# A change to a kernel

A Trainium2 kernel in raw Bass. Each change is traced through the code before it is run; then its result is given, and at the end why.

## The inputs

The reference program's inputs, by name, type and shape:

~~~text
x: float32 [16, 64, 128]
ctx_1024: float32 [16, 64, 128]
mask_BxS2_bk0: bool [16, 64]
L0_attn_x_proj_mu: float32 [128]
L0_attn_xl_w1: float32 [32, 128]
L0_attn_xl_w2: float32 [160, 32]
L0_attn_xl_b2: float32 [160]
L0_attn_x_out_w: float32 [128, 160]
L0_attn_x_bias: float32 [5, 128]
L0_attn_r_w: float32 [64, 128]
L0_attn_w_w1: float32 [64, 128]
L0_attn_w_w2: float32 [64, 64]
L0_attn_w_b: float32 [64]
L0_attn_k_w: float32 [64, 128]
L0_attn_v_w: float32 [128, 128]
L0_attn_g_w: float32 [128, 128]
L0_attn_bonus: float32 [4, 16]
L0_attn_gn_weight: float32 [128]
L0_attn_gn_bias: float32 [128]
L0_attn_o_w: float32 [128, 128]
L0_xattn_W_Q: float32 [128, 128]
L0_xattn_b_Q: float32 [128]
L0_xattn_W_K: float32 [128, 128]
L0_xattn_b_K: float32 [128]
L0_xattn_W_V: float32 [128, 128]
L0_xattn_b_V: float32 [128]
L0_xattn_W_O: float32 [128, 128]
L0_xattn_b_O: float32 [128]
L0_ffn_router_w1: float32 [128, 128]
L0_ffn_router_w2: float32 [128, 16]
L0_ffn_w1: float32 [16, 128, 256]
L0_ffn_w2: float32 [16, 128, 256]
L0_ffn_w3: float32 [16, 256, 128]
~~~

## The kernel

This version passes the check below. Parts that the changes do not touch are left out, as marked.

~~~python
from contextlib import ExitStack
import concourse.bass as bass
from concourse import mybir
F32 = mybir.dt.float32
BF16 = mybir.dt.bfloat16
U8 = mybir.dt.uint8
U32 = mybir.dt.uint32
F32R = mybir.dt.float32r
ALU = mybir.AluOpType
ACT = mybir.ActivationFunctionType
AX_X = mybir.AxisListType.X
P = 128
B, S, D = 16, 64, 128
NPAIR = B // 2
HP = NPAIR // 2
HT = HP * P
NH, DK, DV = 4, 16, 32
XH, XD = 16, 8
R = 32
E, DFF, CAP = 16, 256, 32
EG = 4
EPS = 1e-5
MASKED = -1e30
KRING = 2
WRING = 4
ROWS = [0, 1]
GATHER = [(0, 0), (1, 0), (0, 1), (1, 1)]
GBANK = [2, 3, 4, 5]
GACT = [4] * (NPAIR // 2) + [3] * (NPAIR // 2)
AFTER = [dict(oT=6, proj=7, x2T=6, hr=7, lg=6), dict(oT=4, proj=5, x2T=4, hr=5, lg=7)]
TAIL = [dict(o=0, oT=2, proj=3, x1T=2, q=0), dict(o=7, oT=6, proj=7, x1T=6, q=7)]
TURN = [5] * 13 + [0, 1, 2]
LEVELS = [1, 2, 4, 8, 16, 32]
def decoder_kernel(nc, ap, cols, out):
    with ExitStack() as ctx:
        def sb(name, shape, dt=F32):
            return ctx.enter_context(nc.sbuf_tensor(name, shape, dt))
        def sem(name):
            return ctx.enter_context(nc.semaphore(name))
        def sbuf(stack):
            return lambda name, shape, dt=F32: stack.enter_context(nc.sbuf_tensor(name, shape, dt))
        wb = sb("wb", [P, ap["wb"].shape[1]])
        cb = sb("cb", [P, ap["cb"].shape[1]], BF16)
        minus_half = sb("minus_half", [P, HP * NH])
        res = sb("res", [P, 2, HP, D])
        stats = sb("stats", [P, 2, HP, 6])
        mv = sb("mv", [P, 2, HP, 2])
# ... lines 48 to 57 left out
        with ExitStack() as attention:
# ... lines 59 to 69 left out
            topi = sa("topi", [P, 2, CAP], U32)
            tsum = sa("tsum", [P, 2])
            dwgt = sa("dwgt", [P, 2, E, CAP])
            wa = sa("wa", [P, ap["wa"].shape[1]])
            key_mask = sa("key_mask", [2, NPAIR, S], U8)
            mask_row = sa("mask_row", [2, NPAIR, S], BF16)
            bqs = sa("bqs", [P, 2])
# ... lines 77 to 123 left out
        xh = sb("xh", [P, E, B, CAP], F32R)
        xl = sb("xl", [P, E, B, CAP], F32R)
        wh = sb("wh", [P, 3, 3, DFF], F32R)
        wl = sb("wl", [P, 3, 3, DFF], F32R)
        def const(name):
            pack, rows, at, n = cols[name]
            return {"wa": wa, "wb": wb, "cb": cb}[pack][0:rows, at:at + n]
        ident = const("ident")
        ps = ctx.enter_context(nc.psum_tensor("ps", [P, 8, 512], F32))
        def bank(hf, i):
            return ps[:, 4 * hf + i, :]
        ld_x, ld_wa, ld_xtm, ld_ctx, ld_wb = sem("ld_x"), sem("ld_wa"), sem("ld_xtm"), sem("ld_ctx"), sem("ld_wb")
        ld_c, ld_e = sem("ld_c"), [sem(f"ld_e{q}") for q in range(2)]
        stored = sem("stored")
        dve_chain, pool_chain, act_chain = sem("dve_chain"), sem("pool_chain"), sem("act_chain")
        names = """zeroed delta_done lerp_done low1_mm low1_done mix_mm mixA_done mixB_done x2_mm muls_done shifted
            r_mm k_mm w1_mm wlow_done w2_mm expw_done tot_ready v_mm g_mm v_done gate_t_done gate_done
            kbonus_done kmix_done kdecay_done rx_ready lvl_mm att_done upd_r upd_k upd_t o_mm gcen_done gsq_done gvar_done
            grstd_done ghalf_done gw_done gb_done gcw_done gout_done oT_mm oT_done proj_mm veps_done rstd_done x1_done x1b_done x1T_mm x1T_done
            kv_mm kc_done vhead_done khead_done const_done q_mm qdiag_done s_mm scen_done smax_done prob_done pT_mm
            pT_done pv_mm oatt_done x2_done x2T_mm x2T_done hr_mm th_done hr_done lg_mm lmax_done lexp_done top_done
            didx_done dwgt_done row_mm pick_done xg_mm xg_done col_mm pcol_done eq_done place_done
            gate_mm wh_done wl_done hh_done hl_done x2h_done x2l_done y_act xg_act xg_dve up_mm sg_done hid_done y_mm yT_done yTT_mm y_done moe_mm moeT_done fin_mm x3_done""".split()
        s = {n: sem(n) for n in names}
        block = ctx.enter_context(nc.Block())
        @block.sync
        def _(sp):
            sp.dma_start(xT[:].rearrange("p b s -> p (b s)"), ap["xT"]).then_inc(ld_x, 16)
            sp.dma_start(ctxT[:].rearrange("p a b s -> p (a b s)"), ap["ctxT"]).then_inc(ld_ctx, 16)
            sp.dma_start(wb[:], ap["wb"]).then_inc(ld_wb, 16)
            sp.dma_start(cb[:], ap["cb"]).then_inc(ld_c, 16)
            sp.dma_start(key_mask[:], ap["key_mask"]).then_inc(ld_c, 16)
            sp.dma_start(x_tm[:], ap["x"].rearrange("(n a) s d -> (a s) n d", a=2)).then_inc(ld_xtm, 16)
            for k in range(E // 2):
                if 2 * k >= WRING:
                    sp.wait_ge(s["wl_done"], 2 * k - WRING + 2)
                at = 2 * k % WRING
                sp.dma_start(ew[:, at:at + 2].rearrange("p e w f -> p (e w f)"), ap["ew"][:, 2 * k * 3 * DFF:(2 * k + 2) * 3 * DFF]).then_inc(ld_e[k % 2], 16)
            for hf in range(2):
                sp.wait_ge(s["x3_done"], hf + 1)
                sp.dma_start(out[8 * hf:8 * hf + 8].rearrange("(n a) s d -> (a s) n d", a=2), x3[:, hf]).then_inc(stored, 16)
            sp.wait_ge(stored, 32)
        @block.tensor
        def _(pe):
            pe.wait_ge(ld_wa, 16)
            for hf in range(2):
                pe.wait_ge(s["lerp_done"], hf + 1)
                pe.matmul(bank(hf, 0)[0:R, :], const("xl_w1T"), lerp[:, hf, :], start=True, stop=True).then_inc(s["low1_mm"], 1)
            for hf in range(2):
                pe.wait_ge(s["low1_done"], hf + 1)
                pe.matmul(bank(hf, 1), const("xl_w2T")[:, 0:P], low1[:, hf, :], start=True, stop=True).then_inc(s["mix_mm"], 1)
                pe.matmul(bank(hf, 2)[0:R, :], const("xl_w2T")[:, P:], low1[:, hf, :], start=True, stop=True).then_inc(s["mix_mm"], 1)
            slot = [0, 3, 1, 2, 0]
            for n in range(5):
                for hf in range(2):
                    if n == 0:
                        pe.wait_ge(s["mixA_done"], hf + 1)
                    if n == 3:
                        pe.wait_ge(s["mixB_done"], hf + 1)
                    if n == 4:
                        pe.wait_ge(s["muls_done"], hf + 1)
                    if n < 4:
                        pe.matmul(bank(hf, slot[n]), const("xout")[:, n * D:(n + 1) * D], mixA[:, hf, :],
                                  start=True, stop=True).then_inc(s["x2_mm"], 1)
                    else:
                        pe.matmul(bank(hf, slot[n]), const("xout4"), mixB[:, hf, :], start=True, stop=True).then_inc(s["x2_mm"], 1)
            def split(n, hf, w, b, at):
                src = shiftd[:, hf, n, :].rearrange("p (n a s) -> p a n s", a=2, s=S)
                for par in range(2):
                    mm = pe.matmul(bank(hf, b)[64 * par:64 * par + 64, at:at + HP * S], w, src[:, par],
                                   start=True, stop=True)
                return mm
            for hf in range(2):
                pe.wait_ge(s["shifted"], hf + 1)
                pe.wait_ge(s["muls_done"], 2 + hf + 1)
                split(0, hf, const("r_wT"), 3, 0).then_inc(s["r_mm"], 1)
            for hf in range(2):
                pe.wait_ge(s["shifted"], 2 + hf + 1)
                pe.wait_ge(s["muls_done"], 4 + hf + 1)
                pe.matmul(bank(hf, 1)[0:64, :], const("w_w1T"), shiftd[:, hf, 1, :], start=True, stop=True).then_inc(s["w1_mm"], 1)
            for hf in range(2):
                pe.wait_ge(s["shifted"], 4 + hf + 1)
                pe.wait_ge(s["rx_ready"], hf + 1)
                split(2, hf, const("k_wT"), 3, HP * S).then_inc(s["k_mm"], 1)
            for hf in range(2):
# ... lines 209 to 212 left out
                                   start=True, stop=True)
                mm.then_inc(s["w2_mm"], 1)
            for hf in range(2):
                pe.wait_ge(s["shifted"], 6 + hf + 1)
                pe.wait_ge(s["muls_done"], 6 + hf + 1)
                for n in range(HP):
                    mm = pe.matmul(bank(hf, 2)[:, n * D:(n + 1) * D], shiftd[:, hf, 3, n * P:(n + 1) * P], const("v_wT"),
                                   start=True, stop=True)
                mm.then_inc(s["v_mm"], 1)
            for hf in range(2):
                pe.wait_ge(s["shifted"], 8 + hf + 1)
                for n in range(HP):
                    mm = pe.matmul(bank(hf, 0)[:, n * D:(n + 1) * D], shiftd[:, hf, 4, n * P:(n + 1) * P], const("g_wT"),
                                   start=True, stop=True)
                mm.then_inc(s["g_mm"], 1)
            pe.wait_ge(ld_ctx, 16)
            pe.wait_ge(ld_wb, 16)
            for hf in range(2):
                pe.wait_ge(s["expw_done"], hf + 1)
# ... lines 232 to 273 left out
            def transposes(b, src, signal):
                for q in range(HP):
                    mm = pe.transpose(ps[:, b, q * P:(q + 1) * P], src[:, q, :], ident)
                mm.then_inc(s[signal], 1)
            def project(hf, b, w):
                for q in range(HP):
                    mm = pe.matmul(ps[:, b, q * P:(q + 1) * P], oT[:, hf, q * P:(q + 1) * P], w, start=True, stop=True)
                mm.then_inc(s["proj_mm"], 1)
# ... lines 282 to 300 left out
            def scores(i):
                q, g = i // 2, i % 2
                if i % NPAIR == 0:
                    pe.wait_ge(s["qdiag_done"], i // NPAIR + 1)
                if g == 0:
                    pe.wait_ge(s["khead_done"], q + 1)
                if i >= 2:
                    pe.wait_ge(s["scen_done"], i - 1)
                pe.matmul(ps[:, i % 2, :], qdiag[:, g, q, :], khead[:, g, q % KRING], start=True, stop=False)
                pe.matmul(ps[:, i % 2, :], const("parsel"), mask_row[:, q, None, :].broadcast_to([2, 8, S]),
                          start=False, stop=True).then_inc(s["s_mm"], 1)
            def weigh(i):
                q, g = i // 2, i % 2
                if i >= 2:
                    pe.wait_ge(s["pT_done"], i - 1)
                pe.wait_ge(s["prob_done"], i + 1)
                for c in range(4):
                    mm = pe.transpose(ps[:, 2 + i % 2, c * P:(c + 1) * P], prob[:, i % 2, c * P:(c + 1) * P], ident)
                mm.then_inc(s["pT_mm"], 1)
            def values(i):
                q, g = i // 2, i % 2
                pe.wait_ge(s["pT_done"], i + 1)
                if q >= 2 and g == 0:
                    pe.wait_ge(s["oatt_done"], q - 1)
                o = ps[:, 4 + q % 2, 0:288].rearrange("p (a c x) -> p a c x", a=2, c=8)
                for c in range(4):
                    mm = pe.matmul(o[:, :, 4 * g + c, :], probT[:, i % 2, c, :],
                                   vhead[:, q, :, 4 * g + c].rearrange("p a h x -> p a (h x)"), start=True, stop=True)
                mm.then_inc(s["pv_mm"], 1)
            def turn_outputs(hf):
                pe.wait_ge(s["oatt_done"], HP * hf + HP)
                transposes(AFTER[hf]["oT"], oatt[:, HP * hf:HP * hf + HP].rearrange("p n h d -> p n (h d)"), "oT_mm")
            def project_outputs(hf):
                pe.wait_ge(s["oT_done"], 2 + hf + 1)
                project(hf, AFTER[hf]["proj"], const("W_O"))
            def turn_x2(hf):
                pe.wait_ge(s["x2_done"], hf + 1)
                transposes(AFTER[hf]["x2T"], x2[:, hf], "x2T_mm")
            def router_hidden(hf):
                pe.wait_ge(s["x2T_done"], hf + 1)
                pe.matmul(ps[:, AFTER[hf]["hr"], :], const("router_w1"), xTn[:, hf, :], start=True, stop=True).then_inc(s["hr_mm"], 1)
            def router_logits(hf):
                pe.wait_ge(s["hr_done"], hf + 1)
                for b in range(8):
                    mm = pe.matmul(ps[:, AFTER[hf]["lg"], 0:S], const("router_w2")[:, (7 - b) * E:(7 - b) * E + P], hr[:, hf, b * S:(b + 1) * S],
                                   start=(b == 0), stop=(b == 7))
                mm.then_inc(s["lg_mm"], 1)
# ... lines 348 to 367 left out
            def columns(hf):
                pe.wait_ge(s["lexp_done"], hf + 1)
                pe.wait_ge(s["dwgt_done"], hf + 1)
                b = AFTER[hf]["lg"]
                for eg in range(4):
                    pe.matmul(ps[:, b, 128 + eg * 8:136 + eg * 8], didx[:, hf, EG * eg:EG * eg + EG, :].rearrange("p e j -> p (e j)"),
                              const("bsel8b"), start=True, stop=True)
                    mm = pe.matmul(ps[:, b, 192 + eg * 8:200 + eg * 8], dwgt[:, hf, EG * eg:EG * eg + EG, :].rearrange("p e j -> p (e j)"),
                                   const("bsel8"), start=True, stop=True)
                mm.then_inc(s["col_mm"], 1)
            def row(q):
                if q % HP == 0:
                    pe.wait_ge(s["didx_done"], q // HP + 1)
                if q >= 2:
                    pe.wait_ge(s["pick_done"], q - 1)
                pe.matmul(ps[:, ROWS[q % 2], :], const("bsel")[:, (q % HP) * P:(q % HP + 1) * P],
                          didx[:, q // HP].rearrange("p e j -> p (e j)"), start=True, stop=True).then_inc(s["row_mm"], 1)
# ... lines 385 to 420 left out
            def three(out_ps, w_at, rhs_h, rhs_l, first, last):
                w_h, w_l = wh[:, w_at[0], w_at[1], w_at[2]], wl[:, w_at[0], w_at[1], w_at[2]]
                pe.matmul(out_ps, w_h, rhs_h, start=first, stop=False)
                pe.matmul(out_ps, w_h, rhs_l, start=False, stop=False)
                return pe.matmul(out_ps, w_l, rhs_h, start=False, stop=last)
            def up(e):
                pe.wait_ge(s["wl_done"], e + 1)
                for f in range(2):
                    fs = slice(f * P, (f + 1) * P)
                    r_h, r_l = (x[:, e].rearrange("p b j -> p (b j)") for x in (xh, xl))
                    if e >= 1:
                        pe.wait_ge(s["sg_done"], 2 * (e - 1) + f + 1)
                    three(ps[:, 2 * f, :], (e % 3, 0, fs), r_h, r_l, True, True).then_inc(s["gate_mm"], 1)
                    if e >= 1:
                        pe.wait_ge(s["hid_done"], 2 * (e - 1) + f + 1)
                    three(ps[:, 2 * f + 1, :], (e % 3, 1, fs), r_h, r_l, True, True).then_inc(s["up_mm"], 1)
            def down(e):
                if e >= 1:
                    pe.wait_ge(s["yT_done"], e)
                for f in range(2):
                    pe.wait_ge(s["hl_done"], 2 * e + f + 1)
                    mm = three(ps[:, 4, :], (e % 3, 2, slice(f * P, (f + 1) * P)), hid_h[:, e % 2, f, :], hid_l[:, e % 2, f, :], f == 0, f == 1)
                mm.then_inc(s["y_mm"], 1)
            def turn(k):
                eg, t = k // 4, k % 4
                pe.wait_ge(s["yT_done"], EG * eg + EG)
                if 1 <= k <= 12:
                    pe.wait_ge(s["y_done"], k)
                for b in range(4):
                    mm = pe.transpose(ps[:, TURN[k], b * P:(b + 1) * P],
                                      yT[:, eg % 2, 4 * t + b].rearrange("p e j -> p (e j)"), ident)
                mm.then_inc(s["yTT_mm"], 1)
            def put(k):
                eg, t = k // 4, k % 4
                if k < 12:
                    pe.wait_ge(s["y_done"], k + 1)
                elif k % 2 == 0:
                    pe.wait_ge(s["y_done"], 13 + (k - 12) // 2)
                else:
                    pe.wait_ge(s["y_act"], 1 + (k - 12) // 2)
                if k % 2 == 0:
                    pe.wait_ge(s["place_done"], k // 2 + 1)
                for b in range(4):
                    bb = 4 * t + b
                    mm = pe.matmul(ps[:, 6 + bb // 8, (bb % 8) * S:(bb % 8 + 1) * S], y[:, k % 4, b, :], place[:, eg, bb, :],
                                   start=(eg == 0 and bb % 8 == 0), stop=(eg == 3), skip_group_check=True)
                mm.then_inc(s["moe_mm"], 1)
# ... lines 468 to 484 left out
        def _(pool):
            done = [0]
            def link(ins):
                done[0] += 1
                ins.then_inc(pool_chain, 1)
                pool.wait_ge(pool_chain, done[0])
            pool.wait_ge(ld_x, 16)
            link(pool.tensor_tensor(delta[:, :, 1:S], xT[:, :, 0:S - 1], xT[:, :, 1:S], ALU.subtract))
            pool.tensor_scalar(delta[:, :, 0:1], xT[:, :, 0:1], -1.0, None, ALU.mult).then_inc(s["delta_done"], 1)
            for t in (kbonus, kdecay):
                pool.memset(t[:], 0.0).then_inc(s["zeroed"], 1)
            pool.memset(minus_half[:], -0.5).then_inc(s["const_done"], 1)
            xh = xT[:].rearrange("p (f b) s -> p f (b s)", f=2)
            for n in range(5):
                for hf in range(2):
                    pool.wait_ge(s["muls_done"], 2 * n + hf + 1)
                    pool.tensor_tensor(shiftd[:, hf, n, :], shiftd[:, hf, n, :], xh[:, hf, :], ALU.add).then_inc(s["shifted"], 1)
            pool.memset(vhead[:], 0.0).then_inc(s["zeroed"], 1)
            pool.wait_ge(s["zeroed"], 3)
            for hh in range(2):
                link(pool.memset(vhead[64 * hh:64 * hh + 64, :, :, :, hh, XD:XD + 1].rearrange("p n a c x -> p (n a c) x"), 1.0))
            pool.wait_ge(s["g_mm"], 2)
            pool.memset(qdiag[:], 0.0).then_inc(s["zeroed"], 1)
            pool.wait_ge(s["kdecay_done"], 2)
            for lv in range(5):
                n = LEVELS[lv]
                for hf in range(2):
# ... lines 512 to 519 left out
                    tot = total[lv][:, hf].rearrange("p g (b two) -> p g b two", two=2)
                    pool.tensor_tensor(total[lv + 1][:, hf], tot[:, :, :, 0], tot[:, :, :, 1], ALU.mult).then_inc(s["upd_t"], 1)
                    pool.wait_ge(s["upd_t"], 2 * lv + hf + 1)
                    for par in range(2):
# ... lines 524 to 530 left out
            pool.wait_ge(s["upd_k"], 10)
            pool.wait_ge(ld_wb, 16)
            for hf in range(2):
                half_gate = gate_t[:, hf].rearrange("p (q d) -> p q d", d=D)
                pool.wait_ge(s["ghalf_done"], hf + 1)
                pool.tensor_tensor(gate[:, hf].rearrange("p (q d) -> p q d", d=D), half_gate,
                                   const("gnw")[:, None, :].broadcast_to([P, HP, D]), ALU.mult).then_inc(s["gw_done"], 1)
                pool.wait_ge(s["gw_done"], hf + 1)
                pool.tensor_tensor(half_gate, half_gate, const("gnb")[:, None, :].broadcast_to([P, HP, D]), ALU.mult).then_inc(s["gb_done"], 1)
            for hf in range(2):
                if hf == 0:
# ... lines 542 to 544 left out
            def inverse_deviation(k, hf):
                pool.wait_ge(s["veps_done"], 2 * k + hf + 1)
                pool.tensor_tensor(rstd[:, hf], veps[:, hf], minus_half[:, 0:HP], ALU.pow).then_inc(s["rstd_done"], 1)
            for hf in range(2):
                pool.wait_ge(s["kc_done"], hf + 1)
                for q in range(HP):
                    if hf == 0 and q == KRING:
                        for h2 in range(2):
                            inverse_deviation(0, h2)
                        for h2 in range(2):
                            pool.wait_ge(s["x1T_mm"], h2 + 1)
                            pool.tensor_tensor(x1[:, h2], x1[:, h2], const("b_O")[:, None, :].broadcast_to([P, HP, D]), ALU.add).then_inc(s["x1b_done"], 1)
                    if HP * hf + q >= KRING:
                        pool.wait_ge(s["s_mm"], 2 * (HP * hf + q - KRING) + 2)
# ... lines 559 to 562 left out
            for hf in range(2):
                inverse_deviation(1, hf)
                pool.wait_ge(s["x2h_done"], hf + 1)
                pool.tensor_tensor(x2l[:, hf], x2[:, hf], x2h[:, hf].bitcast(F32), ALU.subtract).then_inc(s["x2l_done"], 1)
            def rest_of_weights(e):
                pool.wait_ge(s["wh_done"], e + 1)
                pool.tensor_tensor(wl[:, e % 3], ew[:, e % WRING], wh[:, e % 3].bitcast(F32), ALU.subtract).then_inc(s["wl_done"], 1)
            for e in range(E):
                rest_of_weights(e)
                if 2 <= e < 10:
                    eg, hf = (e - 2) // 2, e % 2
                    pool.wait_ge(s["eq_done"], e - 1)
                    pl = place[:, eg, 8 * hf:8 * hf + 8, :]
                    pool.tensor_tensor(pl, pl, pcol[:, hf, 1, eg, :, None].broadcast_to([P, 8, S]), ALU.mult).then_inc(s["place_done"], 1)
            for hf in range(2):
                inverse_deviation(2, hf)
        @block.scalar
        def _(act):
            done = [0]
            def link(ins):
                done[0] += 1
                ins.then_inc(act_chain, 1)
                act.wait_ge(act_chain, done[0])
            act.dma_start(wa[:], ap["wa"]).then_inc(ld_wa, 16)
            act.wait_ge(ld_wa, 16)
            for hf in range(2):
                act.wait_ge(s["low1_mm"], hf + 1)
                act.activation(low1[:, hf, :], bank(hf, 0)[0:R, :], ACT.Tanh).then_inc(s["low1_done"], 1)
            for hf in range(2):
                act.wait_ge(s["mix_mm"], 2 * hf + 1)
                act.activation(mixA[:, hf, :], bank(hf, 1), ACT.Tanh, bias=const("xl_b2")).then_inc(s["mixA_done"], 1)
                act.wait_ge(s["mix_mm"], 2 * hf + 2)
                act.activation(mixB[:, hf, :], bank(hf, 2)[0:R, :], ACT.Tanh, bias=const("xl_b24")).then_inc(s["mixB_done"], 1)
            for hf in range(2):
                act.wait_ge(s["w1_mm"], hf + 1)
                act.activation(wlow[:, hf, :], bank(hf, 1)[0:64, :], ACT.Tanh).then_inc(s["wlow_done"], 1)
            for hf in range(2):
                act.wait_ge(s["k_mm"], hf + 1)
                if hf == 0:
                    act.wait_ge(s["zeroed"], 2)
                kps = bank(hf, 3)[:, HP * S:].rearrange("p (q s) -> p q s", s=S)
                for par in range(2):
# ... lines 605 to 612 left out
            for hf in range(2):
                act.wait_ge(s["w2_mm"], hf + 1)
                act.activation(expw[:, hf, :], bank(hf, 1)[:, 0:HP * S], ACT.Exp, bias=const("w_b")).then_inc(s["expw_done"], 1)
                act.wait_ge(s["expw_done"], hf + 1)
                for h in range(NH):
# ... lines 618 to 620 left out
            for hf in range(2):
                act.wait_ge(s["v_mm"], hf + 1)
                act.activation(v_tm[:, hf].rearrange("p q d -> p (q d)"), bank(hf, 2), ACT.Copy).then_inc(s["v_done"], 1)
            for hf in range(2):
                act.wait_ge(s["g_mm"], hf + 1)
                act.activation(gate_t[:, hf, :], bank(hf, 0), ACT.Tanh, scale=0.5).then_inc(s["gate_t_done"], 1)
            for hf in range(2):
                act.wait_ge(s["lvl_mm"], hf + 1)
# ... lines 629 to 634 left out
            for hf in range(2):
                act.wait_ge(s["gate_done"], hf + 1)
                act.activation(gate_t[:, hf, :], gate[:, hf, :], ACT.Copy, scale=0.5).then_inc(s["ghalf_done"], 1)
            act.wait_ge(ld_wb, 16)
            for hf in range(2):
                act.wait_ge(s["kv_mm"], hf + 1)
# ... lines 641 to 650 left out
            def copy_T(dst, hf, b, mm_sem, k, done_sem):
                act.wait_ge(s[mm_sem], k)
                act.activation(dst[:, hf, :], ps[:, b, :], ACT.Copy).then_inc(s[done_sem], 1)
# ... lines 654 to 659 left out
            def queries(hf):
                act.wait_ge(s["q_mm"], hf + 1)
                for g in range(2):
                    for par in range(2):
                        rows = slice(64 * par, 64 * par + 64)
                        mm = act.activation(qdiag[rows, g, HP * hf:HP * hf + HP, 64 * par:64 * par + 64],
                                            ps[rows, TAIL[hf]["q"], 256 * g:256 * g + 256].rearrange("p (q s) -> p q s", s=S),
                                            ACT.Identity, bias=bqs[rows, g:g + 1], scale=XD ** -0.5)
                mm.then_inc(s["qdiag_done"], 1)
# ... lines 669 to 685 left out
            def router_tanh(hf):
                act.wait_ge(s["hr_mm"], hf + 1)
                act.activation(hr[:, hf, :], ps[:, AFTER[hf]["hr"], :], ACT.Tanh, scale=0.5).then_inc(s["th_done"], 1)
            def round_x2(hf):
                act.wait_ge(s["x2_done"], hf + 1)
                act.activation(x2h[:, hf], x2[:, hf], ACT.Copy).then_inc(s["x2h_done"], 1)
            def router_exp(hf):
                act.wait_ge(s["lmax_done"], hf + 1)
                act.activation(lexp[:, hf, :], ps[:, AFTER[hf]["lg"], 0:S], ACT.Exp, bias=lmax[:, hf:hf + 1], scale=0.5,
                               accum_out=lsum[:, hf:hf + 1]).then_inc(s["lexp_done"], 1)
            def round_weights(e):
                act.wait_ge(ld_e[e // 2 % 2], 16 * (e // 4 + 1))
                if e >= 3:
                    act.wait_ge(s["y_mm"], e - 2)
                act.activation(wh[:, e % 3], ew[:, e % WRING], ACT.Copy).then_inc(s["wh_done"], 1)
            def gathered(q):
                for k in range(GACT[q]):
                    par, part = GATHER[k]
                    act.wait_ge(s["xg_mm"], 4 * q + k + 1)
                    act.activation((xh, xl)[part][:, :, 2 * q + par, :], ps[:, GBANK[k], :].rearrange("p (e j) -> p e j", e=E),
                                   ACT.Copy).then_inc(s["xg_act"], 1)
# ... lines 707 to 750 left out
        def _(dve):
            done = [0]
            def link(ins):
                done[0] += 1
                ins.then_inc(dve_chain, 1)
                dve.wait_ge(dve_chain, done[0])
            dve.wait_ge(ld_wa, 16)
            dve.wait_ge(s["delta_done"], 1)
            dve.wait_ge(pool_chain, 1)
            xh = xT[:].rearrange("p (f b) s -> p f (b s)", f=2)
            dh = delta[:].rearrange("p (f b) s -> p f (b s)", f=2)
            for hf in range(2):
                dve.scalar_tensor_tensor(lerp[:, hf, :], dh[:, hf], const("mu"), xh[:, hf], ALU.mult, ALU.add).then_inc(s["lerp_done"], 1)
            link(dve.memset(attT[:], 0.0))
            dve.wait_ge(ld_c, 32)
            link(dve.tensor_scalar(mask_row[:], key_mask[:], MASKED, None, ALU.mult))
            slot = [0, 3, 1, 2, 0]
            for n in range(5):
                for hf in range(2):
                    dve.wait_ge(s["x2_mm"], 2 * n + hf + 1)
                    dve.scalar_tensor_tensor(shiftd[:, hf, n, :], bank(hf, slot[n]), const("x_bias")[:, n:n + 1], dh[:, hf],
                                             ALU.add, ALU.mult).then_inc(s["muls_done"], 1)
            for hf in range(2):
                dve.wait_ge(s["r_mm"], hf + 1)
                rps = bank(hf, 3)[:, 0:HP * S].rearrange("p (q s) -> p q s", s=S)
                dve.tensor_tensor(rdecay[:, hf].rearrange("p (q h) s -> p q h s", h=NH), rps[:, :, None, :].broadcast_to([P, HP, NH, S]),
                                  const("hm4")[:, None, :, None].broadcast_to([P, HP, NH, S]), ALU.mult).then_inc(s["rx_ready"], 1)
            for hf in range(2):
                dve.wait_ge(s["gate_t_done"], hf + 1)
                dve.scalar_tensor_tensor(gate[:, hf, :], gate_t[:, hf, :], 1.0, bank(hf, 0), ALU.add, ALU.mult).then_inc(s["gate_done"], 1)
            dve.wait_ge(ld_wb, 16)
            masks = const("masks").bitcast(U32).rearrange("p (l n) -> p l n", l=7)
            for step in range(7):
                n = LEVELS[max(step - 1, 0)]
                for hf in range(2):
# ... lines 786 to 790 left out
                    if 1 <= step <= 5:
# ... lines 792 to 799 left out
                        tt = total[lv][:, hf].rearrange("p g (b two) -> p g b two", two=2)[:, :, :, 0]
                        dve.tensor_tensor(rd, rd, tt[:, :, :, None].broadcast_to([P, HP * NH, S // (2 * n), n]), ALU.mult).then_inc(s["upd_r"], 1)
            dve.wait_ge(ld_wb, 16)
            dve.wait_ge(pool_chain, 3)
            for hf in range(2):
                dve.wait_ge(s["kv_mm"], 2 + hf + 1)
                for hh in range(2):
# ... lines 807 to 811 left out
            for hf in range(2):
# ... lines 813 to 815 left out
                link(dve.tensor_scalar(gsum[:, hf], gsum[:, hf], 1.0 / DV, None, ALU.mult))
                dve.tensor_tensor(gcen[:, hf], o, gsum[:, hf, :, None].broadcast_to([P, HP * NH, DV]), ALU.subtract).then_inc(s["gcen_done"], 1)
            for hf in range(2):
                dve.wait_ge(s["gsq_done"], hf + 1)
                link(dve.reduce_sum(gvar[:, hf], gsq[:, hf], AX_X))
                dve.tensor_scalar(gvar[:, hf], gvar[:, hf], 1.0 / DV, EPS, ALU.mult, ALU.add).then_inc(s["gvar_done"], 1)
            for hf in range(2):
                dve.wait_ge(s["gw_done"], hf + 1)
                gc = gcen[:, hf].rearrange("p g v -> p (g v)")
                dve.tensor_tensor(gc, gc, gate[:, hf, :], ALU.mult).then_inc(s["gcw_done"], 1)
            for hf in range(2):
                dve.wait_ge(s["grstd_done"], hf + 1)
# ... lines 828 to 831 left out
                g2 = gout[:, hf].rearrange("p q d -> p (q d)")
                dve.tensor_tensor(g2, g2, gate_t[:, hf, :], ALU.add).then_inc(s["gout_done"], 1)
            def residual(hf, b, other):
                link(dve.tensor_tensor(res[:, hf], ps[:, b].rearrange("p (q d) -> p q d", q=HP), other, ALU.add))
                for q in range(HP):
                    mm = dve.bn_stats(stats[:, hf, q, :], res[:, hf, q, :])
                link(mm)
                for q in range(HP):
                    mm = dve.bn_aggr(mv[:, hf, q, :], stats[:, hf, q, :])
                link(mm)
                dve.tensor_scalar(veps[:, hf], mv[:, hf, :, 1], EPS, None, ALU.add).then_inc(s["veps_done"], 1)
            def normalise(k, hf, dst, signal):
                dve.wait_ge(s["rstd_done"], 2 * k + hf + 1)
                for q in range(HP):
                    mm = dve.tensor_scalar(dst[:, hf, q, :], res[:, hf, q, :], mv[:, hf, q, 0:1], rstd[:, hf, q:q + 1],
                                           ALU.subtract, ALU.mult)
                mm.then_inc(s[signal], 1)
            dve.wait_ge(ld_xtm, 16)
            for hf in range(2):
                dve.wait_ge(s["proj_mm"], hf + 1)
# ... lines 852 to 854 left out
            def divide(q):
                dve.wait_ge(s["pv_mm"], 2 * q + 2)
                for par in range(2):
                    rows = slice(64 * par, 64 * par + 64)
                    o = ps[rows, 4 + q % 2, 144 * par:144 * par + 144].rearrange("p (h x) -> p h x", x=XD + 1)
                    mm = dve.reciprocal(oden[rows, q % 2], o[:, :, XD])
                link(mm)
                for par in range(2):
                    rows = slice(64 * par, 64 * par + 64)
                    o = ps[rows, 4 + q % 2, 144 * par:144 * par + 144].rearrange("p (h x) -> p h x", x=XD + 1)
                    mm = dve.tensor_tensor(oatt[rows, q], o[:, :, 0:XD], oden[rows, q % 2, :, None].broadcast_to([64, XH, XD]), ALU.mult)
                mm.then_inc(s["oatt_done"], 1)
            def residual_x1(hf):
                dve.wait_ge(s["proj_mm"], 2 + hf + 1)
                dve.wait_ge(s["x1b_done"], hf + 1)
                residual(hf, AFTER[hf]["proj"], x1[:, hf])
# ... lines 871 to 885 left out
            def router_gate(hf):
                dve.wait_ge(s["th_done"], hf + 1)
                dve.scalar_tensor_tensor(hr[:, hf, :], hr[:, hf, :], 1.0, ps[:, AFTER[hf]["hr"], :], ALU.add, ALU.mult).then_inc(s["hr_done"], 1)
            def router_max(hf):
                dve.wait_ge(s["lg_mm"], hf + 1)
                link(dve.tensor_reduce(lmax[:, hf:hf + 1], ps[:, AFTER[hf]["lg"], 0:S], AX_X, ALU.max))
                dve.tensor_scalar(lmax[:, hf:hf + 1], lmax[:, hf:hf + 1], -0.5, None, ALU.mult).then_inc(s["lmax_done"], 1)
            def router_softmax(hf):
                dve.wait_ge(s["lexp_done"], hf + 1)
                link(dve.reciprocal(lrec[:, hf:hf + 1], lsum[:, hf:hf + 1]))
                link(dve.tensor_scalar(pr[:, hf, 0], lexp[:, hf, :], lrec[:, hf:hf + 1], None, ALU.mult))
            def best_eight(hf, k):
                k8 = slice(8 * k, 8 * k + 8)
                link(dve.max(topv[:, hf, k8], pr[:, hf, k % 2]))
                link(dve.max_index(topi[:, hf, k8], topv[:, hf, k8], pr[:, hf, k % 2]))
                if k < CAP // 8 - 1:
                    link(dve.match_replace(pr[:, hf, (k + 1) % 2], topv[:, hf, k8], pr[:, hf, k % 2], -1.0))
            def spread(hf):
                he = const("hme")[:, :, None].broadcast_to([P, E, CAP])
                dve.reduce_sum(tsum[:, hf:hf + 1], topv[:, hf], AX_X)
                link(dve.tensor_copy(topf[:, hf], topi[:, hf]))
                dve.tensor_tensor(didx[:, hf], topf[:, hf, None, :].broadcast_to([P, E, CAP]), he, ALU.mult).then_inc(s["didx_done"], 1)
                link(dve.tensor_scalar(tsum[:, hf:hf + 1], tsum[:, hf:hf + 1], 1e-9, None, ALU.add))
                link(dve.reciprocal(tsum[:, hf:hf + 1], tsum[:, hf:hf + 1]))
                link(dve.tensor_scalar(topw[:, hf], topv[:, hf], tsum[:, hf:hf + 1], None, ALU.mult))
                dve.tensor_tensor(dwgt[:, hf], topw[:, hf, None, :].broadcast_to([P, E, CAP]), he, ALU.mult).then_inc(s["dwgt_done"], 1)
            def columns(hf):
                dve.wait_ge(s["col_mm"], hf + 1)
                dve.tensor_copy(pcol[:, hf].rearrange("p a g b -> p a (g b)"),
                                ps[:, AFTER[hf]["lg"], 128:256].rearrange("p (a x) -> p a x", a=2)[:, :, 0:32]).then_inc(s["pcol_done"], 1)
            def gathered(q):
                par, part = GATHER[3]
                dve.wait_ge(s["xg_mm"], 4 * q + 4)
                dve.tensor_copy((xh, xl)[part][:, :, 2 * q + par, :], ps[:, GBANK[3], :].rearrange("p (e j) -> p e j", e=E)).then_inc(s["xg_dve"], 1)
            def make_pick(q):
                dve.wait_ge(s["row_mm"], q + 1)
                if q >= 2:
                    dve.wait_ge(s["xg_mm"], 4 * (q - 1))
                dve.tensor_scalar(pick[:, q % 2, :], ps[:, ROWS[q % 2], :], const("tcol"), None, ALU.is_equal).then_inc(s["pick_done"], 1)
# ... lines 925 to 955 left out
            def copy_y(k):
                dve.wait_ge(s["yTT_mm"], k + 1)
                if k >= 4:
                    dve.wait_ge(s["moe_mm"], k - 3)
                dve.tensor_copy(y[:, k % 4].rearrange("p b d -> p (b d)"), ps[:, TURN[k], :]).then_inc(s["y_done"], 1)
            for e in range(E):
                for f in range(2):
                    dve.wait_ge(s["sg_done"], 2 * e + f + 1)
                    dve.wait_ge(s["up_mm"], 2 * e + f + 1)
                    if e >= 1:
                        dve.wait_ge(s["hl_done"], 2 * (e - 1) + f + 1)
                    dve.tensor_tensor(hid[:, f, :], sg[:, f, :], ps[:, 2 * f + 1, :], ALU.mult).then_inc(s["hid_done"], 1)
                for f in range(2):
                    dve.wait_ge(s["hh_done"], 2 * e + f + 1)
                    dve.tensor_tensor(hid_l[:, e % 2, f, :], hid[:, f, :], hid_h[:, e % 2, f, :].bitcast(F32), ALU.subtract).then_inc(s["hl_done"], 1)
                if e < 8:
                    eg, hf = e // 2, e % 2
# ... lines 973 to 984 left out
def kernel(**inputs):
    import numpy as np
    import concourse.bacc as bacc
    from concourse.bass_utils import run_bass_kernel_spmd
    i = {k.removeprefix("L0_"): np.asarray(v) for k, v in inputs.items()}
    packs = {"wa": [], "wb": [], "cb": []}
    cols = {}
    def put(pack, name, a):
        a = np.asarray(a)
        a = a.reshape(a.shape[0], -1)
        full = np.zeros((P, a.shape[1]), a.dtype)
        full[:a.shape[0]] = a
        cols[name] = (pack, a.shape[0], sum(x.shape[1] for x in packs[pack]), a.shape[1])
        packs[pack].append(full)
    f32 = np.float32
    import ml_dtypes
    bf = ml_dtypes.bfloat16
    part = np.arange(P)
    tok = part % S
    put("wa", "mu", i["attn_x_proj_mu"][:, None])
    put("wa", "xl_w1T", i["attn_xl_w1"].T)
    put("wa", "xl_w2T", i["attn_xl_w2"].T)
    put("wa", "xl_b2", i["attn_xl_b2"][:P, None])
    put("wa", "xl_b24", i["attn_xl_b2"][P:, None])
    mixers = np.zeros((P, 4, D), f32)
    for n in range(4):
        mixers[n * R:(n + 1) * R, n] = i["attn_x_out_w"].T[n * R:(n + 1) * R]
    put("wa", "xout", mixers)
    put("wa", "xout4", i["attn_x_out_w"].T[P:])
    put("wa", "x_bias", i["attn_x_bias"].T)
    put("wa", "r_wT", i["attn_r_w"].T)
# ... lines 1016 to 1032 left out
    put("wb", "b_Q", np.tile(i["xattn_b_Q"].reshape(2, 64), (1, 2)).T)
    put("wb", "b_K", np.tile(i["xattn_b_K"].reshape(2, 64), (1, 2)).T)
# ... lines 1035 to 1071 left out
    ap = {k: nc.dram_tensor("in_" + k, v.shape, mybir.dt.from_np(v.dtype), kind="ExternalInput").ap() for k, v in arrays.items()}
    out = nc.dram_tensor("out_0", (B, S, D), F32, kind="ExternalOutput").ap()
# ... lines 1074 to 1077 left out
~~~

## The check

Each version is built for the chip and then run in the instruction-level simulator with its race detector on. The run must end, and the outputs must be finite and agree with the reference within bounds. A version can fail by a data race, a semaphore race, a deadlock, NaN or inf, wrong values, a read of memory that it has not written, or a refusal by the build. The simulator fills memory that was never written with NaN and refuses most reads of bytes that still belong to an earlier tile.

## Change 1, to the kernel above

~~~diff
--- before.py
+++ after.py
@@ -22,6 +22,7 @@
 EPS = 1e-5
 MASKED = -1e30
 KRING = 2
+WARM0 = 10
 WRING = 4
 ROWS = [0, 1]
 GATHER = [(0, 0), (1, 0), (0, 1), (1, 1)]
@@ -41,6 +42,7 @@
             return lambda name, shape, dt=F32: stack.enter_context(nc.sbuf_tensor(name, shape, dt))
         wb = sb("wb", [P, ap["wb"].shape[1]])
         cb = sb("cb", [P, ap["cb"].shape[1]], BF16)
+        zeros = sb("zeros", [P, 512], BF16)
         minus_half = sb("minus_half", [P, HP * NH])
         res = sb("res", [P, 2, HP, D])
         stats = sb("stats", [P, 2, HP, 6])
@@ -70,6 +72,7 @@
             topi = sa("topi", [P, 2, CAP], U32)
             tsum = sa("tsum", [P, 2])
             dwgt = sa("dwgt", [P, 2, E, CAP])
+            w0 = sa("w0", [P, ap["w0"].shape[1]])
             wa = sa("wa", [P, ap["wa"].shape[1]])
             key_mask = sa("key_mask", [2, NPAIR, S], U8)
             mask_row = sa("mask_row", [2, NPAIR, S], BF16)
@@ -127,16 +130,16 @@
         wl = sb("wl", [P, 3, 3, DFF], F32R)
         def const(name):
             pack, rows, at, n = cols[name]
-            return {"wa": wa, "wb": wb, "cb": cb}[pack][0:rows, at:at + n]
+            return {"w0": w0, "wa": wa, "wb": wb, "cb": cb}[pack][0:rows, at:at + n]
         ident = const("ident")
         ps = ctx.enter_context(nc.psum_tensor("ps", [P, 8, 512], F32))
         def bank(hf, i):
             return ps[:, 4 * hf + i, :]
-        ld_x, ld_wa, ld_xtm, ld_ctx, ld_wb = sem("ld_x"), sem("ld_wa"), sem("ld_xtm"), sem("ld_ctx"), sem("ld_wb")
+        ld_x, ld_w0, ld_wa, ld_xtm, ld_ctx, ld_wb = sem("ld_x"), sem("ld_w0"), sem("ld_wa"), sem("ld_xtm"), sem("ld_ctx"), sem("ld_wb")
         ld_c, ld_e = sem("ld_c"), [sem(f"ld_e{q}") for q in range(2)]
         stored = sem("stored")
         dve_chain, pool_chain, act_chain = sem("dve_chain"), sem("pool_chain"), sem("act_chain")
-        names = """zeroed delta_done lerp_done low1_mm low1_done mix_mm mixA_done mixB_done x2_mm muls_done shifted
+        names = """zeros_done zeroed delta_done lerp_done low1_mm low1_done mix_mm mixA_done mixB_done x2_mm muls_done
             r_mm k_mm w1_mm wlow_done w2_mm expw_done tot_ready v_mm g_mm v_done gate_t_done gate_done
             kbonus_done kmix_done kdecay_done rx_ready lvl_mm att_done upd_r upd_k upd_t o_mm gcen_done gsq_done gvar_done
             grstd_done ghalf_done gw_done gb_done gcw_done gout_done oT_mm oT_done proj_mm veps_done rstd_done x1_done x1b_done x1T_mm x1T_done
@@ -145,10 +148,12 @@
             didx_done dwgt_done row_mm pick_done xg_mm xg_done col_mm pcol_done eq_done place_done
             gate_mm wh_done wl_done hh_done hl_done x2h_done x2l_done y_act xg_act xg_dve up_mm sg_done hid_done y_mm yT_done yTT_mm y_done moe_mm moeT_done fin_mm x3_done""".split()
         s = {n: sem(n) for n in names}
+        shifted = [sem(f"shifted{hf}") for hf in range(2)]
         block = ctx.enter_context(nc.Block())
         @block.sync
         def _(sp):
-            sp.dma_start(xT[:].rearrange("p b s -> p (b s)"), ap["xT"]).then_inc(ld_x, 16)
+            for hf in range(2):
+                sp.dma_start(xT[:, 8 * hf:8 * hf + 8].rearrange("p b s -> p (b s)"), ap["xT"][:, HT * hf:HT * hf + HT]).then_inc(ld_x, 16)
             sp.dma_start(ctxT[:].rearrange("p a b s -> p (a b s)"), ap["ctxT"]).then_inc(ld_ctx, 16)
             sp.dma_start(wb[:], ap["wb"]).then_inc(ld_wb, 16)
             sp.dma_start(cb[:], ap["cb"]).then_inc(ld_c, 16)
@@ -165,7 +170,12 @@
             sp.wait_ge(stored, 32)
         @block.tensor
         def _(pe):
-            pe.wait_ge(ld_wa, 16)
+            def stay_warm(n, b):
+                for _ in range(n):
+                    pe.matmul(ps[:, b, :], zeros[:, 0:P], zeros[:], start=True, stop=True)
+            pe.wait_ge(s["zeros_done"], 1)
+            stay_warm(WARM0, 7)
+            pe.wait_ge(ld_w0, 16)
             for hf in range(2):
                 pe.wait_ge(s["lerp_done"], hf + 1)
                 pe.matmul(bank(hf, 0)[0:R, :], const("xl_w1T"), lerp[:, hf, :], start=True, stop=True).then_inc(s["low1_mm"], 1)
@@ -174,19 +184,17 @@
                 pe.matmul(bank(hf, 1), const("xl_w2T")[:, 0:P], low1[:, hf, :], start=True, stop=True).then_inc(s["mix_mm"], 1)
                 pe.matmul(bank(hf, 2)[0:R, :], const("xl_w2T")[:, P:], low1[:, hf, :], start=True, stop=True).then_inc(s["mix_mm"], 1)
             slot = [0, 3, 1, 2, 0]
-            for n in range(5):
-                for hf in range(2):
-                    if n == 0:
-                        pe.wait_ge(s["mixA_done"], hf + 1)
-                    if n == 3:
-                        pe.wait_ge(s["mixB_done"], hf + 1)
-                    if n == 4:
-                        pe.wait_ge(s["muls_done"], hf + 1)
-                    if n < 4:
-                        pe.matmul(bank(hf, slot[n]), const("xout")[:, n * D:(n + 1) * D], mixA[:, hf, :],
-                                  start=True, stop=True).then_inc(s["x2_mm"], 1)
-                    else:
-                        pe.matmul(bank(hf, slot[n]), const("xout4"), mixB[:, hf, :], start=True, stop=True).then_inc(s["x2_mm"], 1)
+            pe.wait_ge(ld_wa, 16)
+            for hf in range(2):
+                pe.wait_ge(s["mixA_done"], hf + 1)
+                pe.wait_ge(s["mixB_done"], hf + 1)
+                for n in range(4):
+                    rows = slice(n * R, n * R + R)
+                    pe.matmul(bank(hf, slot[n]), const("xout")[rows], mixA[rows, hf, :],
+                              start=True, stop=True).then_inc(s["x2_mm"], 1)
+            for hf in range(2):
+                pe.wait_ge(s["muls_done"], hf + 1)
+                pe.matmul(bank(hf, slot[4]), const("xout4"), mixB[:, hf, :], start=True, stop=True).then_inc(s["x2_mm"], 1)
             def split(n, hf, w, b, at):
                 src = shiftd[:, hf, n, :].rearrange("p (n a s) -> p a n s", a=2, s=S)
                 for par in range(2):
@@ -194,15 +202,15 @@
                                    start=True, stop=True)
                 return mm
             for hf in range(2):
-                pe.wait_ge(s["shifted"], hf + 1)
+                pe.wait_ge(shifted[hf], 1)
                 pe.wait_ge(s["muls_done"], 2 + hf + 1)
                 split(0, hf, const("r_wT"), 3, 0).then_inc(s["r_mm"], 1)
             for hf in range(2):
-                pe.wait_ge(s["shifted"], 2 + hf + 1)
+                pe.wait_ge(shifted[hf], 2)
                 pe.wait_ge(s["muls_done"], 4 + hf + 1)
                 pe.matmul(bank(hf, 1)[0:64, :], const("w_w1T"), shiftd[:, hf, 1, :], start=True, stop=True).then_inc(s["w1_mm"], 1)
             for hf in range(2):
-                pe.wait_ge(s["shifted"], 4 + hf + 1)
+                pe.wait_ge(shifted[hf], 3)
                 pe.wait_ge(s["rx_ready"], hf + 1)
                 split(2, hf, const("k_wT"), 3, HP * S).then_inc(s["k_mm"], 1)
             for hf in range(2):
@@ -213,14 +221,14 @@
                                    start=True, stop=True)
                 mm.then_inc(s["w2_mm"], 1)
             for hf in range(2):
-                pe.wait_ge(s["shifted"], 6 + hf + 1)
+                pe.wait_ge(shifted[hf], 4)
                 pe.wait_ge(s["muls_done"], 6 + hf + 1)
                 for n in range(HP):
                     mm = pe.matmul(bank(hf, 2)[:, n * D:(n + 1) * D], shiftd[:, hf, 3, n * P:(n + 1) * P], const("v_wT"),
                                    start=True, stop=True)
                 mm.then_inc(s["v_mm"], 1)
             for hf in range(2):
-                pe.wait_ge(s["shifted"], 8 + hf + 1)
+                pe.wait_ge(shifted[hf], 5)
                 for n in range(HP):
                     mm = pe.matmul(bank(hf, 0)[:, n * D:(n + 1) * D], shiftd[:, hf, 4, n * P:(n + 1) * P], const("g_wT"),
                                    start=True, stop=True)
@@ -488,17 +496,20 @@
                 done[0] += 1
                 ins.then_inc(pool_chain, 1)
                 pool.wait_ge(pool_chain, done[0])
-            pool.wait_ge(ld_x, 16)
-            link(pool.tensor_tensor(delta[:, :, 1:S], xT[:, :, 0:S - 1], xT[:, :, 1:S], ALU.subtract))
-            pool.tensor_scalar(delta[:, :, 0:1], xT[:, :, 0:1], -1.0, None, ALU.mult).then_inc(s["delta_done"], 1)
+            for hf in range(2):
+                pool.wait_ge(ld_x, 16 * hf + 16)
+                bs = slice(8 * hf, 8 * hf + 8)
+                if hf == 1:
+                    pool.wait_ge(s["delta_done"], 2)
+                pool.tensor_tensor(delta[:, bs, 1:S], xT[:, bs, 0:S - 1], xT[:, bs, 1:S], ALU.subtract).then_inc(s["delta_done"], 1)
+                pool.tensor_scalar(delta[:, bs, 0:1], xT[:, bs, 0:1], -1.0, None, ALU.mult).then_inc(s["delta_done"], 1)
             for t in (kbonus, kdecay):
                 pool.memset(t[:], 0.0).then_inc(s["zeroed"], 1)
             pool.memset(minus_half[:], -0.5).then_inc(s["const_done"], 1)
             xh = xT[:].rearrange("p (f b) s -> p f (b s)", f=2)
             for n in range(5):
-                for hf in range(2):
-                    pool.wait_ge(s["muls_done"], 2 * n + hf + 1)
-                    pool.tensor_tensor(shiftd[:, hf, n, :], shiftd[:, hf, n, :], xh[:, hf, :], ALU.add).then_inc(s["shifted"], 1)
+                pool.wait_ge(s["muls_done"], 2 * n + 2)
+                pool.tensor_tensor(shiftd[:, 1, n, :], shiftd[:, 1, n, :], xh[:, 1, :], ALU.add).then_inc(shifted[1], 1)
             pool.memset(vhead[:], 0.0).then_inc(s["zeroed"], 1)
             pool.wait_ge(s["zeroed"], 3)
             for hh in range(2):
@@ -583,8 +594,9 @@
                 done[0] += 1
                 ins.then_inc(act_chain, 1)
                 act.wait_ge(act_chain, done[0])
+            act.dma_start(w0[:], ap["w0"]).then_inc(ld_w0, 16)
             act.dma_start(wa[:], ap["wa"]).then_inc(ld_wa, 16)
-            act.wait_ge(ld_wa, 16)
+            act.wait_ge(ld_w0, 16)
             for hf in range(2):
                 act.wait_ge(s["low1_mm"], hf + 1)
                 act.activation(low1[:, hf, :], bank(hf, 0)[0:R, :], ACT.Tanh).then_inc(s["low1_done"], 1)
@@ -593,6 +605,7 @@
                 act.activation(mixA[:, hf, :], bank(hf, 1), ACT.Tanh, bias=const("xl_b2")).then_inc(s["mixA_done"], 1)
                 act.wait_ge(s["mix_mm"], 2 * hf + 2)
                 act.activation(mixB[:, hf, :], bank(hf, 2)[0:R, :], ACT.Tanh, bias=const("xl_b24")).then_inc(s["mixB_done"], 1)
+            act.wait_ge(ld_wa, 16)
             for hf in range(2):
                 act.wait_ge(s["w1_mm"], hf + 1)
                 act.activation(wlow[:, hf, :], bank(hf, 1)[0:64, :], ACT.Tanh).then_inc(s["wlow_done"], 1)
@@ -754,22 +767,25 @@
                 done[0] += 1
                 ins.then_inc(dve_chain, 1)
                 dve.wait_ge(dve_chain, done[0])
-            dve.wait_ge(ld_wa, 16)
-            dve.wait_ge(s["delta_done"], 1)
-            dve.wait_ge(pool_chain, 1)
+            dve.memset(zeros[:], 0.0).then_inc(s["zeros_done"], 1)
+            dve.wait_ge(ld_w0, 16)
             xh = xT[:].rearrange("p (f b) s -> p f (b s)", f=2)
             dh = delta[:].rearrange("p (f b) s -> p f (b s)", f=2)
             for hf in range(2):
+                dve.wait_ge(s["delta_done"], 2 * hf + 2)
                 dve.scalar_tensor_tensor(lerp[:, hf, :], dh[:, hf], const("mu"), xh[:, hf], ALU.mult, ALU.add).then_inc(s["lerp_done"], 1)
             link(dve.memset(attT[:], 0.0))
             dve.wait_ge(ld_c, 32)
             link(dve.tensor_scalar(mask_row[:], key_mask[:], MASKED, None, ALU.mult))
             slot = [0, 3, 1, 2, 0]
+            dve.wait_ge(ld_wa, 16)
             for n in range(5):
                 for hf in range(2):
-                    dve.wait_ge(s["x2_mm"], 2 * n + hf + 1)
+                    dve.wait_ge(s["x2_mm"], 4 * hf + n + 1 if n < 4 else 9 + hf)
                     dve.scalar_tensor_tensor(shiftd[:, hf, n, :], bank(hf, slot[n]), const("x_bias")[:, n:n + 1], dh[:, hf],
                                              ALU.add, ALU.mult).then_inc(s["muls_done"], 1)
+                dve.wait_ge(s["muls_done"], 2 * n + 1)
+                dve.tensor_tensor(shiftd[:, 0, n, :], shiftd[:, 0, n, :], xh[:, 0], ALU.add).then_inc(shifted[0], 1)
             for hf in range(2):
                 dve.wait_ge(s["r_mm"], hf + 1)
                 rps = bank(hf, 3)[:, 0:HP * S].rearrange("p (q s) -> p q s", s=S)
@@ -800,7 +816,7 @@
                         tt = total[lv][:, hf].rearrange("p g (b two) -> p g b two", two=2)[:, :, :, 0]
                         dve.tensor_tensor(rd, rd, tt[:, :, :, None].broadcast_to([P, HP * NH, S // (2 * n), n]), ALU.mult).then_inc(s["upd_r"], 1)
             dve.wait_ge(ld_wb, 16)
-            dve.wait_ge(pool_chain, 3)
+            dve.wait_ge(pool_chain, 2)
             for hf in range(2):
                 dve.wait_ge(s["kv_mm"], 2 + hf + 1)
                 for hh in range(2):
@@ -987,7 +1003,7 @@
     import concourse.bacc as bacc
     from concourse.bass_utils import run_bass_kernel_spmd
     i = {k.removeprefix("L0_"): np.asarray(v) for k, v in inputs.items()}
-    packs = {"wa": [], "wb": [], "cb": []}
+    packs = {"w0": [], "wa": [], "wb": [], "cb": []}
     cols = {}
     def put(pack, name, a):
         a = np.asarray(a)
@@ -1001,15 +1017,12 @@
     bf = ml_dtypes.bfloat16
     part = np.arange(P)
     tok = part % S
-    put("wa", "mu", i["attn_x_proj_mu"][:, None])
-    put("wa", "xl_w1T", i["attn_xl_w1"].T)
-    put("wa", "xl_w2T", i["attn_xl_w2"].T)
-    put("wa", "xl_b2", i["attn_xl_b2"][:P, None])
-    put("wa", "xl_b24", i["attn_xl_b2"][P:, None])
-    mixers = np.zeros((P, 4, D), f32)
-    for n in range(4):
-        mixers[n * R:(n + 1) * R, n] = i["attn_x_out_w"].T[n * R:(n + 1) * R]
-    put("wa", "xout", mixers)
+    put("w0", "mu", i["attn_x_proj_mu"][:, None])
+    put("w0", "xl_w1T", i["attn_xl_w1"].T)
+    put("w0", "xl_w2T", i["attn_xl_w2"].T)
+    put("w0", "xl_b2", i["attn_xl_b2"][:P, None])
+    put("w0", "xl_b24", i["attn_xl_b2"][P:, None])
+    put("wa", "xout", i["attn_x_out_w"].T[:P])
     put("wa", "xout4", i["attn_x_out_w"].T[P:])
     put("wa", "x_bias", i["attn_x_bias"].T)
     put("wa", "r_wT", i["attn_r_w"].T)
~~~

### Trace

**Step 1. Inventory, in diff order.**
- `WARM0 = 10` is a new constant.
- `zeros` is new: [128, 512] BF16, 1024 bytes per partition, in the outer stack.
- `w0` is new, in the attention stack, and `const` knows the pack "w0".
- `ld_w0`, `zeros_done` and the list `shifted[0..1]` are new semaphores. The name `shifted` leaves the `names` string.
- The SP queue loads xT in two DMAs of 512 columns, both incrementing `ld_x` by 16.
- PE waits `zeros_done`, runs ten warm matmuls into bank 7, then waits `ld_w0`. `ld_wa` is waited later.
- The x2 matmuls become hf-major for n < 4, with K = 32 row slices. n = 4 follows.
- The PE waits on `s["shifted"]` become `shifted[hf]` at 1 to 5.
- Pool computes delta per half. It adds x only for half 1, incrementing `shifted[1]`.
- ACT loads w0 and wa and waits `ld_w0` first, `ld_wa` before wlow.
- DVE memsets `zeros`, waits `delta_done` per half, uses new `x2_mm` counts, and does the half 0 add.
- The `pool_chain` wait goes from 3 to 2.
- Host packing: five items move to w0, and xout becomes 128 columns.

**Step 2. Space.** The new w0 has 1+32+160+1+1 = 195 columns if `xl_w2T` has 160. The wa pack loses those and 384 columns of xout. Net inside the attention stack is −1536 bytes, while `zeros` adds 1024 bytes outside it. Growth is small, and the total cannot be formed because the allocations are partly left out. The overlay of later tensors on the attention region is also left out.

**Step 3. Warm matmuls.** `ps[:, 7, :]` receives [128, 512] from BF16 operands, one full bank. `zeros` is written by `dve.memset(zeros[:], 0.0)`, and `pe.wait_ge(s["zeros_done"], 1)` precedes the read. Bank 7 is `bank(1, 3)`; its next writer is PE itself, at x2 n = 1, hf = 1. The Trainium skill's TensorE page says matmuls start and complete in program order, and nobody reads bank 7 in between. Sound.

**Step 4. w0 and wa readers.** PE reads `xl_w1T` and `xl_w2T` after `ld_w0`. ACT reads `xl_b2` and `xl_b24` after `act.wait_ge(ld_w0, 16)`. DVE reads `mu` after `ld_w0`. `xout` and `xout4` follow `pe.wait_ge(ld_wa, 16)`, and `x_bias` follows DVE's `ld_wa` wait. Each of these semaphores serves one DMA. The host line turning packs into `arrays` is left out.

**Step 5. x2 matmuls.** The operands are `const("xout")[rows]` [32, 128] and `mixA[rows, hf]` [32, 512]. Both start at partition 0, 32, 64 or 96, so they are legal row tiles. The old matrix held zeros outside those rows, so the products are the same. For one hf the banks are 0, 3, 1, 2, so different row tiles never share a bank in that group. Bank 0 was released by `low1_done`, bank 1 by `mixA_done` and bank 2 by `mixB_done`. At n = 4, bank 0 is reused after `muls_done` ≥ hf + 1, which covers n = 0 of that hf.

**Step 6. Counts of `x2_mm`.** PE order is hf 0 n 0..3 → 1..4, hf 1 → 5..8, n = 4 → 9, 10. DVE waits 1, 5, then 2, 6, then 3, 7, then 4, 8, then 9, 10. All match. Could this deadlock? n = 4 needs `muls_done` 1 and 2, which need only counts 1 and 5. No cycle.

**Step 7. The shifted adds.** DVE: after both muls of n it waits `muls_done` 2n+1, which is the half 0 mul (n = 0: 1; n = 2: 5; n = 4: 9). The ScalarE and VectorE queues are strict FIFO, so 2n+1 means that mul has finished. It then adds `xh[:, 0]` and raises `shifted[0]` to n+1. Pool waits 2n+2 and raises `shifted[1]` to n+1. Regions are disjoint. PE waits 1, 2, 3, 4, 5 per half. The bank waits stay: bank 3 by `muls_done` 3/4, bank 1 by 5/6, bank 2 by 7/8. The g matmul on bank 0 follows `shifted[hf]` ≥ 5, which follows the n = 4 mul. Closed by these waits.

**Step 8. `delta_done`.** Pool increments twice per half. Before half 1 it waits for 2, so a half 1 increment cannot fill DVE's wait for 2. DVE waits 2, then 4. Half 0's writes `1:S` and `0:1` are disjoint. The old link of `pool_chain` is gone; the two vhead memset links are now numbers 1 and 2, which agrees with `pool_chain` 2. Other waits on it in omitted lines cannot be checked.

**Step 9. `ld_x`.** The writers are two DMAs issued one after the other on SP with no wait between:
`sp.dma_start(xT[:, 8 * hf:8 * hf + 8]..., ...).then_inc(ld_x, 16)` for hf = 0, 1. The reader is `pool.wait_ge(ld_x, 16 * hf + 16)`. The second wait, 32, needs all increments of both DMAs and is exact.

Is the first wait, 16, tied to the first DMA? The Trainium skill's DMA page says each DMA's 16 is a sum of single increments from up to 16 engines that finish independently, and that completion is not FIFO per issuing engine. With both in flight, 16 can come from, say, 12 engines of the half 0 load and 4 of the half 1 load. Sharing one queue does not repair this. The same page warns that two in-flight DMAs on one semaphore let a wait of 16·(k+1) pass before DMA k has landed.

Does another line close it? SP has no wait between the two issues, and Pool waits on nothing else before `delta[:, 0:8, 1:S] = xT...`. DVE's lerp and half 0 add rely on Pool's wait. Other places in the kernel avoid the pattern: `ld_c` has two DMAs but is waited at 32, `stored` is waited at 32, and `ld_e` has two semaphores with reuse held back by `wl_done`. Nothing closes it here. The same gap also leaves Pool's half 0 read unordered against the half 0 DMA's write.

**Step 10. Semaphore total.** Roughly 110 names plus about twenty others stays under the 256 on the core, of which some are reserved. No printed use of `s["shifted"]` remains.

**Step 11. Weighing.** Everything but `ld_x` holds on the printed lines. The wait for 16 on `ld_x` can be met by increments of different DMAs. That is a semaphore race present in the program whatever the schedule, with the unordered read of xT as its consequence. The expected first failure is the semaphore race. The remaining doubt is whether the detector treats two loads of one queue as ordered.

Verdict before the run: it fails with a semaphore race (chance of passing: 13 in 100).

### Result

The version failed with a semaphore race.

~~~text
SemaphoreRace: Pool (I-1421) waits for semaphore $100 ld_x >= 16, which can be met by SP (I-52) (incremented it to 16) and also by SP (I-53) (incremented it to 32): on hardware the wait may pass after either.
~~~

## Trying a fix

Step 9 found this fault. SP (I-52) and SP (I-53) are the two xT loads, both incrementing semaphore $100 ld_x, and Pool (I-1421) is the half 0 wait for 16. Each half needs its own semaphore, as the list ld_e already does.

~~~diff
--- before.py
+++ after.py
@@ -136,5 +136,6 @@
         def bank(hf, i):
             return ps[:, 4 * hf + i, :]
-        ld_x, ld_w0, ld_wa, ld_xtm, ld_ctx, ld_wb = sem("ld_x"), sem("ld_w0"), sem("ld_wa"), sem("ld_xtm"), sem("ld_ctx"), sem("ld_wb")
+        ld_x = [sem(f"ld_x{hf}") for hf in range(2)]
+        ld_w0, ld_wa, ld_xtm, ld_ctx, ld_wb = sem("ld_w0"), sem("ld_wa"), sem("ld_xtm"), sem("ld_ctx"), sem("ld_wb")
         ld_c, ld_e = sem("ld_c"), [sem(f"ld_e{q}") for q in range(2)]
         stored = sem("stored")
@@ -154,5 +155,5 @@
         def _(sp):
             for hf in range(2):
-                sp.dma_start(xT[:, 8 * hf:8 * hf + 8].rearrange("p b s -> p (b s)"), ap["xT"][:, HT * hf:HT * hf + HT]).then_inc(ld_x, 16)
+                sp.dma_start(xT[:, 8 * hf:8 * hf + 8].rearrange("p b s -> p (b s)"), ap["xT"][:, HT * hf:HT * hf + HT]).then_inc(ld_x[hf], 16)
             sp.dma_start(ctxT[:].rearrange("p a b s -> p (a b s)"), ap["ctxT"]).then_inc(ld_ctx, 16)
             sp.dma_start(wb[:], ap["wb"]).then_inc(ld_wb, 16)
@@ -498,5 +499,5 @@
                 pool.wait_ge(pool_chain, done[0])
             for hf in range(2):
-                pool.wait_ge(ld_x, 16 * hf + 16)
+                pool.wait_ge(ld_x[hf], 16)
                 bs = slice(8 * hf, 8 * hf + 8)
                 if hf == 1:
~~~

Each half's load now has its own semaphore, and Pool's wait for 16 on ld_x[hf] can be met by that load alone. DVE's reads of xT follow through delta_done. The patch adds one semaphore and no SBUF bytes. The remaining risks are a left-out line that still uses ld_x as one semaphore, a left-out count on pool_chain, and a second fault that the first one hid; a pass is likely. Chance of passing: 86 in 100.

The patched version passed the check.

The run confirms the cure: each wait for 16 on `ld_x[hf]` counts one load only, and no printed order is added. Both loads can still be in flight together, so the split of the change stays, at the price of one semaphore. The pass also answers the forecast's doubts about left-out uses of `ld_x` and `pool_chain`, which were guesses. The patched version was not run on a chip.

## Why change 1 failed

The Trainium skill's DMA page gives the rule: up to 16 engines each post +1 on their own, so two DMAs in flight on one semaphore can reach 16 before the first has landed. Before the change one DMA filled `ld_x`, so 16 had one source. A chip could therefore compute `delta` from an unlanded part of xT (not run).

The trace in hindsight. The forecast was right, by the right cause; step 9 decided it.

Step 10 is off in "about twenty others": the printed code after the change has 15 (`ld_x`, `ld_w0`, `ld_wa`, `ld_xtm`, `ld_ctx`, `ld_wb`, `ld_c`, two `ld_e`, `stored`, three chains, two `shifted`). With 107 names that makes 122, and the patched version has 123, still under the 256 on the core, of which some are reserved.

The result settles the doubt in step 11: the increments of these two loads from one queue are not taken as ordered. Steps 2 and 8 rested partly on left-out lines, and said so; the patched version passed with those lines as they are.

To carry over. When one load is split into several DMAs that share a semaphore, check every wait that does not count all of their increments. Each increment that the wait leaves out must be ordered after the wait, or after the increments that the wait counts. Otherwise the wait identifies no particular DMA, even on one queue.
